# A change to a kernel

A Trainium2 kernel in raw Bass. Each change is traced through the code before it is run; then its result is given, and at the end why.

## The inputs

From the reference program:

~~~python
kernel_name = 'mk_metaformer_d1_conv_nhwc1024_r4_0f139f'
~~~

The reference program's inputs, by name, type and shape:

~~~text
x: float32 [8, 16, 16, 256]
L0_conv_Wq: float32 [256, 256]
L0_conv_bq: float32 [256]
L0_conv_Wk: float32 [256, 256]
L0_conv_bk: float32 [256]
L0_conv_Wv: float32 [256, 256]
L0_conv_bv: float32 [256]
L0_conv_Wo: float32 [256, 256]
L0_conv_bo: float32 [256]
L0_conv_sigma: float32 [1]
L0_ffn_wg: float32 [256, 8]
L0_ffn_w1: float32 [8, 256, 1024]
L0_ffn_w2: float32 [8, 1024, 256]
~~~

## The kernel

This version passes the check below. Parts that the changes do not touch are left out, as marked.

~~~python
import numpy as np
from contextlib import ExitStack
import concourse.bass as bass
from concourse import mybir
B, HH, WW, D = 8, 16, 16, 256
TB = HH * WW
N = B * TB
P = 128
DC = D // P
NT = N // P
E, F = 8, 1024
CAP = N // E
FC = F // P
EPS_C, EPS_T = 1e-6, 1e-5
EXTRA = E + 2
COL_LOGIT, COL_MEAN, COL_TOK = D, D + E, D + E + 1
VW = D + EXTRA
RW = E * VW
# ... lines 19 to 25 stand in the diff
def shape_constants():
    p = np.arange(P)
    k = np.arange(P)
    kk = np.arange(TB)
    same_row = (p[:, None] // WW) == (k[None, :] // WW)
    dist_row = np.where(same_row, (p[:, None] % WW - k[None, :] % WW) ** 2, 0)
    same_col = (p[:, None] % WW) == (kk[None, :] % WW)
    dist_col = [np.where(same_col, ((t * P + p[:, None]) // WW - kk[None, :] // WW) ** 2, 0) for t in range(TB // P)]
    upper = k[:, None] <= k[None, :]
    rank = np.tile(E - np.arange(E), (P, 2))
    off_row, off_col = np.where(same_row, 0, OFF), np.where(same_col, 0, OFF)
    base = np.where(p[:, None] == 0, np.arange(E) / E - 1.0, 0.0)
    table = np.concatenate([E * upper, dist_row, off_row, *dist_col, off_col, rank, base], 1).astype(np.float32)
    table = (table.view(np.uint32) >> 16).astype(np.uint16)
    ident = np.eye(P, dtype=np.float32)
    token = np.arange(NT)[None, :] * P + p[:, None]
    place = np.broadcast_to(E * np.arange(CAP), (P, CAP))
    token = np.concatenate([token, place], 1).astype(np.float32)
    return np.ascontiguousarray(table), ident, np.ascontiguousarray(token)
TABLE_W = 3 * P + 3 * TB + 3 * E
def wait_apart(eng, sem, value, passed):
    wait(eng, sem, value)
    eng.sem_inc(passed, 1)
def wait(eng, sem, value):
    if isinstance(value, int) and value <= 0:
        return
    eng.wait_ge(sem, value)
class Chain:
    def __init__(self, eng, sem):
        self.eng, self.sem, self.n = eng, sem, 0
    def mark(self, instruction):
        instruction.then_inc(self.sem, 1)
        self.n += 1
    def done(self, instruction=None):
        if instruction is not None:
            self.mark(instruction)
        self.eng.wait_ge(self.sem, self.n)
def build(nc, x, Wq, bq, Wk, bk, Wv, bv, Wo, bo, sigma, wg, w1, w2, tables_in, eye, tokens, slots, out):
    f32, f32r, bf16, i32, u32 = mybir.dt.float32, mybir.dt.float32r, mybir.dt.bfloat16, mybir.dt.int32, mybir.dt.uint32
    ALU, ACT, AX = mybir.AluOpType, mybir.ActivationFunctionType, mybir.AxisListType
    ctx = ExitStack()
    with ctx:
        def sb(name, shape, dt=f32):
            return ctx.enter_context(nc.sbuf_tensor(name, shape, dt))
        def bank(name):
            return ctx.enter_context(nc.psum_tensor(name, [P, 512], f32))
        def sem(name):
            return ctx.enter_context(nc.semaphore(name))
        table_in = sb("table_in", [P, TABLE_W], mybir.dt.uint16)
        table = table_in[:, :].bitcast(bf16)
        upper, dist_row, off_row = (table[:, n * P:(n + 1) * P] for n in range(3))
        dist_col, off_col = table[:, 3 * P:3 * P + 2 * TB], table[:, 3 * P + 2 * TB:3 * P + 3 * TB]
        rank = table[:, 3 * P + 3 * TB:TABLE_W - E].rearrange("p (a b) -> p a b", a=2)
        base = table[:, TABLE_W - E:TABLE_W]
        ident_sb = sb("ident", [P, P])
        ident = ident_sb[:, :]
        token = sb("token", [P, NT])
        ones = sb("ones", [P, P], bf16)
# ... lines 84 to 91 stand in the diff
        wg_sb = sb("wg_sb", [P, DC, E])
        sigma_sb = sb("sigma_sb", [1, 1])
        decay = sb("decay", [P, 2])
        mask_row, mask_col = sb("mask_row", [P, P]), sb("mask_col", [P, 2 * TB])
        a_high, a_low = (sb(f"a_{n}", [P, DC, D], f32r) for n in ("high", "low"))
        woT = sb("woT", [P, DC, VW])
        m_high, m_low = (sb(f"m_{n}", [P, DC, MW], f32r) for n in ("high", "low"))
        wgc = sb("wgc", [P, DC, EXTRA])
        ow = sb("ow", [P, EXTRA])
        qbias = sb("qbias", [P, DC])
        obias = sb("obias", [P, D])
        scrap = sb("scrap", [P, 1])
        minus_half = sb("minus_half", [P, NT])
        sl_sb = sb("sl", [P, NT * VW])
        sl = sl_sb[:, :].rearrange("p (t r) -> p t r", t=NT)
        x_sb = sl_sb[:, 0:NT * D].rearrange("p (t d) -> p t d", t=NT)
        stats = sb("stats", [P, NT, 6])
        mean_var = sb("mean_var", [P, NT, 2])
        var_eps, minus_mean, rstd, nmr, std = (sb(n, [P, NT]) for n in ("var_eps", "minus_mean", "rstd", "nmr", "std"))
        xn = sb("xn", [P, 2, D])
        xb = [sb(f"xb{j}", [P, 2, VW]) for j in range(3)]
        xT_high, xT_low = ([sb(f"xT_{n}{j}", [P, DC, TB], f32r) for j in range(2)] for n in ("high", "low"))
        qT_high, qT_low = (sb(f"qT_{n}", [P, DC, TB], f32r) for n in ("high", "low"))
        v_sb = [sb(f"v_sb{j}", [P, 2, MW]) for j in range(2)]
        s_row, s_col = sb("s_row", [P, 2, P]), sb("s_col", [P, 2, TB])
        ntop = sb("ntop", [P, 2, 2])
        e_row, e_col = sb("e_row", [P, 2, P]), sb("e_col", [P, 2, TB])
        esum, einv = ([sb(f"{n}{j}", [P, 4]) for j in range(2)] for n in ("esum", "einv"))
        ratio = sb("ratio", [P, 2])
        pT = sb("pT", [P, 2, TB])
        row = [sb(f"row{j}", [P, 2, VW]) for j in range(2)]
        row_last, slot_last = sb("row_last", [P, 2, VW]), sb("slot_last", [P, 2], i32)
        lmax, rmax = sb("lmax", [P, 2]), sb("rmax", [P, 2])
        ranked = sb("ranked", [P, 2, E])
        chosen = sb("chosen", [P, 2, E], bf16)
        both = sb("both", [P, E], bf16)
        before = [sb(f"before{j}", [P, E], bf16) for j in range(2)]
        counted = sb("counted", [P, 2, E])
        place_of = [sb(f"place_of{j}", [P, 2]) for j in range(2)]
        slot = [sb(f"slot{j}", [P, 2], i32) for j in range(2)]
        empty = sb("empty", [P, VW])
        ss_g, var_g, rstd_g, gsum, share_g, gate_g = (sb(n, [P, NT]) for n in ("ss_g", "var_g", "rstd_g", "gsum", "share_g", "gate_g"))
        exp_g = [sb(f"exp_g{j}", [P, 2, E]) for j in range(2)]
        xs = [sb(f"xs{j}", [P, 2, D]) for j in range(2)]
        xg_high, xg_low = ([sb(f"xg_{n}{j}", [P, DC, CAP], f32r) for j in range(2)] for n in ("high", "low"))
        w1_high, w1_low = ([sb(f"w1_{n}{j}", [P, DC, F], f32r) for j in range(2)] for n in ("high", "low"))
        w2_high, w2_low = ([sb(f"w2_{n}{j}", [P, FC, D], f32r) for j in range(2)] for n in ("high", "low"))
        h_high, h_low = ([sb(f"h_{n}{j}", [P, FC, CAP], f32r) for j in range(2)] for n in ("high", "low"))
        y = [sb(f"y{j}", [P, 2, D]) for j in range(2)]
# ... lines 141 to 147 stand in the diff
            return ctx.enter_context(nc.psum_tensor(name, [P, 2, 512], f32))
        def halves(a):
            return a.rearrange("p (a b) -> p a b", a=2)
        bank_xT, bank_q, bank_s, bank_pT = (bank(f"bank_{n}") for n in ("xT", "q", "s", "pT"))
        ps_xT, ps_q, ps_s, ps_pT = (halves(b[:, :]) for b in (bank_xT, bank_q, bank_s, bank_pT))
        ps_v, ps_o = two_banks("banks_v"), two_banks("banks_o")
        ps_count, ps_count_late = (halves(a) for a in (ps_v[:, 0, MW:MW + 2 * E], bank_xT[:, 0:2 * E]))
        ps_x0 = [ps_q[:, 0, :], ps_s[:, 0, :]]
# ... lines 156 to 162 stand in the diff
        ps_y = [halves(ps_v[:, 1, :]), ps_pT]
        ps_gT = [halves(ps_o[:, j, :]) for j in range(2)]
        ps_y_last = [ps_gT[0][:, 0, :], ps_y[1][:, 1, :]]
# ... lines 166 to 172 stand in the diff
        w1_high_ready, w1_split, w2_high_ready = (sem(n) for n in ("w1_high_ready", "w1_split", "w2_high_ready"))
        w2_low_ready = [sem(f"w2_low_ready{h}") for h in range(2)]
        row_free, y_free = sem("row_free"), sem("y_free")
        slots_in = [sem(f"slots_in{j}") for j in range(4)]
        x2_stored, x2_stored_last = [sem(f"x2_stored{j}") for j in range(2)], sem("x2_stored_last")
        row_sent, row_sent_last = [sem(f"row_sent{j}") for j in range(2)], sem("row_sent_last")
        y_sent = [sem(f"y_sent{j}") for j in range(2)]
        slots_empty, empty_ready = sem("slots_empty"), sem("empty_ready")
        ones_ready = sem("ones_ready")
        wide_ready = sem("wide_ready")
        setup_step = sem("setup_step")
        fold_a, fold_wo, fold_m = sem("fold_a"), sem("fold_wo"), sem("fold_m")
        qbias_made, wgsum_made, wo_wgc_made, obias_made = (sem(n) for n in ("qbias_made", "wgsum_made", "wo_wgc_made", "obias_made"))
        a_high_ready, a_ready, wo_ready, m_high_ready, m_ready, b_ready = (sem(n) for n in (
            "a_high_ready", "a_ready", "wo_ready", "m_high_ready", "m_ready", "b_ready"))
        gate_m_high_ready = sem("gate_m_high_ready")
        wgc_ready, wo_wgc_ready, qbias_ready = sem("wgc_ready"), sem("wo_wgc_ready"), sem("qbias_ready")
        var_ready, rstd_ready, nmr_ready, std_ready = (sem(n) for n in ("var_ready", "rstd_ready", "nmr_ready", "std_ready"))
        xn_ready, xb_ready = sem("xn_ready"), sem("xb_ready")
        xT_made, xT_high_ready, xT_ready = sem("xT_made"), sem("xT_high_ready"), sem("xT_ready")
        q_made, q_high_ready, q_ready = sem("q_made"), sem("q_high_ready"), sem("q_ready")
        s_made, top_ready = sem("s_made"), sem("top_ready")
        v_made, v_ready, pre_ready = sem("v_made"), sem("v_ready"), sem("pre_ready")
        e_ready, u_ready = sem("e_ready"), sem("u_ready")
        pT_made, pT_ready = sem("pT_made"), sem("pT_ready")
        o_made, x2_ready = sem("o_made"), sem("x2_ready")
        before_ready = sem("before_ready")
        chosen_ready, count_made, count_read, slot_ready = (sem(n) for n in ("chosen_ready", "count_made", "count_read", "slot_ready"))
# ... lines 201 to 225 left out
        def x_group(i):
            return next(g for g, (a, b) in enumerate(X_GROUPS) if a <= 2 * i < b)
# ... lines 228 to 233 left out
        def onehots(eng, n, which=range(2)):
            for t in which:
# ... lines 236 to 248 left out
        def _(sp):
# ... lines 250 to 255 left out
            sp.dma_start(ident_sb[:, :], eye).then_inc(eye_in, 16)
# ... lines 257 to 267 left out
            for e in range(E):
                sp.dma_start(slots_view[:, e, :, :], empty[:, None, :].to_broadcast([P, 2, VW])).then_inc(slots_empty, 16)
            sp.wait_ge(m_ready, 1)
# ... lines 271 to 293 left out
            sp.wait_ge(row_sent_last, 32)
            def load_slots(e, group):
                sp.dma_start(sl[:, tiles(e), :], slots_view[:, e, :, :]).then_inc(slots_in[group], 16)
            load_slots(1, 1)
            sp.wait_ge(xs0_ready, 2)
            load_slots(0, 0)
            load_slots(2, 2)
            def load_w2(e, h):
                sp.wait_ge(w2_low_ready[h], e)
                sp.dma_start(w2_in_sb[:, w2_half[h], :], w2_view[e][:, w2_half[h], :]).then_inc(w2_in[h], 16)
            load_w2(1, 1)
            load_w2(1, 0)
            for e in range(3, E):
                load_slots(e, 3)
            sp.sem_inc(y_free, 2)
            for e in range(2, E):
                if e < E - 1:
                    sp.wait_ge(w1_split, e + 1)
                    sp.dma_start(w1_in_sb[:, :, :], w1_view[e + 1]).then_inc(w1_in, 16)
                load_w2(e, 0)
                load_w2(e, 1)
                sp.wait_ge(y_sent[e % 2], 32 * (e // 2))
                sp.sem_inc(y_free, 1)
            for j in range(2):
                sp.wait_ge(y_sent[j], 32 * (E // 2))
        @block.gpsimd
        def _(pool):
# ... lines 321 to 327 stand in the diff
                a, b = X_GROUPS[g]
                pool.wait_ge(var_ready, g + 1)
                nc.gpsimd.tensor_tensor(rstd[:, a:b], var_eps[:, a:b], minus_half[:, a:b], ALU.pow).then_inc(rstd_ready, 1)
                pool.wait_ge(rstd_ready, g + 1)
                nc.gpsimd.tensor_tensor(nmr[:, a:b], minus_mean[:, a:b], rstd[:, a:b], ALU.mult).then_inc(nmr_ready, 1)
# ... lines 333 to 344 stand in the diff
                return nc.gpsimd.tensor_tensor(w1_low[0][:, c, :], w1_in_sb[:, c, :], w1_high[0][:, c, :].bitcast(f32), ALU.subtract)
            first_w1_low(0)
            first_w1_low(1).then_inc(w1_split, 1)
            first_rstd(3)
            pre = Chain(pool, pre_step)
            def pre_residual(i):
                j, rows = i % 2, xb[i % 3]
                own = rows[:, :, COL_LOGIT:COL_LOGIT + E]
                pool.wait_ge(v_ready, i + 1)
                pool.wait_ge(std_ready, x_group(i) + 1)
                wait(pool, x2_ready, 2 * (i - 2))
                pre.mark(nc.gpsimd.tensor_tensor(own, v_sb[j][:, :, VW:MW], std[:, tiles(i)].unsqueeze(2).to_broadcast([P, 2, E]), ALU.mult))
                nc.gpsimd.tensor_tensor(rows[:, :, COL_MEAN], minus_mean[:, tiles(i)], ow[:, E:E + 1].to_broadcast([P, 2]), ALU.add)
                nc.gpsimd.tensor_copy(rows[:, :, COL_TOK], token[:, tiles(i)])
                pre.done()
                nc.gpsimd.tensor_tensor(own, own, ow[:, None, 0:E].to_broadcast([P, 2, E]), ALU.add).then_inc(pre_ready, 1)
            def x_and_bias(i):
                wait(pool, x2_ready, 2 * (i - 2))
                nc.gpsimd.tensor_tensor(xb[i % 3][:, :, 0:D], x_sb[:, tiles(i), :],
                                        obias[:, None, :].to_broadcast([P, 2, D]), ALU.add).then_inc(xb_ready, 1)
            def scatter_rows(i):
                wait_apart(pool, slot_ready, i + 1, pool_passed)
                for t in range(2):
                    nc.gpsimd.indirect_dma_start(
                        slot_rows, bass.IndirectOffsetOnAxis(ap=slot_of(i)[:, t:t + 1].bitcast(u32), axis=0),
                        row_of(i)[:, t, :], None, bounds_check=E * N - 1, oob_is_err=False).then_inc(
                            row_sent_last if i == B - 1 else row_sent[i % 2], 16)
# ... lines 372 to 383 left out
            first_rstd(4)
            pool.wait_ge(slots_empty, 16 * E)
            for i in range(2, B - 1):
# ... lines 387 to 389 left out
                if i == 3:
                    first_rstd(5)
# ... lines 392 to 411 left out
            def split_w2(e, parts):
                for n, h in enumerate(parts):
# ... lines 414 to 450 left out
        def _(pe):
# ... lines 452 to 475 left out
            def transpose_x(i):
                pe.wait_ge(xn_ready, i + 1)
                wait(pe, xT_ready, i)
                for t in range(2):
                    for c in range(DC):
                        step = nc.tensor.transpose(ps_xT[:, c, t * P:(t + 1) * P], xn[:, t, c * P:(c + 1) * P], ident)
                step.then_inc(xT_made, 1)
            def query(i):
                j = i % 2
                pe.wait_ge(xT_high_ready, i + 1)
                wait(pe, q_ready, i)
                for d in range(DC):
                    step = three_passes(ps_q[:, d, :], [(a_high[:, c, chunk[d]], a_low[:, c, chunk[d]]) for c in range(DC)],
                                        [(xT_high[j][:, c, :], xT_low[j][:, c, :]) for c in range(DC)],
                                        before_last=(lambda: pe.wait_ge(xT_ready, i + 1)) if d == 0 else None)
                step.then_inc(q_made, 1)
            def scores(i):
                j = i % 2
                pe.wait_ge(q_high_ready, i + 1)
                wait(pe, top_ready, 4 * i)
                for t in range(2):
                    three_passes(scores_of(i, t), [(qT_high[:, c, chunk[t]], qT_low[:, c, chunk[t]]) for c in range(DC)],
                                 [(xT_high[j][:, c, :], xT_low[j][:, c, :]) for c in range(DC)], last="stationary",
                                 before_last=(lambda: pe.wait_ge(q_ready, i + 1)) if t == 0 else None).then_inc(s_made, 1)
            def values(i, which=range(2)):
                j = i % 2
                wait(pe, v_ready, i)
                if 0 in which:
                    wait(pe, count_read, i - 1)
                for t in which:
                    step = three_passes(ps_v[:, t, 0:MW], [(xT_high[j][:, c, chunk[t]], xT_low[j][:, c, chunk[t]]) for c in range(DC)],
                                        [(m_high[:, c, :], m_low[:, c, :]) for c in range(DC)])
# ... lines 508 to 510 left out
                for t in range(2):
                    pe.wait_ge(u_ready, 2 * i + t + 1)
                    for c in range(2):
                        step = nc.tensor.transpose(pT_of(i, t)[:, c, t * P:(t + 1) * P], e_col[:, t, c * P:(c + 1) * P], ident)
                    step.then_inc(pT_made, 1)
            def attention_out(i, t):
                pe.wait_ge(pT_ready, 2 * i + (t + 1 if i == B - 1 else 2))
                pe.wait_ge(v_ready, i + 1)
                wait(pe, x2_ready, 2 * (i - 1) + t + 1)
                if i == 0:
                    pe.wait_ge(b_ready, 1)
                for c in range(2):
                    step = nc.tensor.matmul(ps_o[:, t, 0:VW], pT[:, c, t * P:(t + 1) * P], v_sb[i % 2][:, c, 0:VW], start=c == 0, stop=c == 1)
                step.then_inc(o_made, 1)
            def counts(i):
                pe.wait_ge(chosen_ready, i + 1)
                wait(pe, before_ready, i)
                wait(pe, count_read, i)
                if i < EARLY:
                    pe.wait_ge(v_ready, i + 2)
                ps, b = count_of(i), before[i % 2]
                nc.tensor.matmul(ps[:, 0, :], upper, chosen[:, 0, :], start=True, stop=False)
                nc.tensor.matmul(ps[:, 0, :], ones[:, :], b[:, :], start=False, stop=True)
                nc.tensor.matmul(ps[:, 1, :], upper, chosen[:, 1, :], start=True, stop=False)
                nc.tensor.matmul(ps[:, 1, :], ones[:, :], chosen[:, 0, :], start=False, stop=False)
                nc.tensor.matmul(ps[:, 1, :], ones[:, :], b[:, :], start=False, stop=True).then_inc(count_made, 1)
            def fold_logits():
                for d in range(DC):
# ... lines 539 to 544 stand in the diff
                for d in range(DC):
                    step = product(ps_v[:, d, 0:VW], wv_sb, woT, chunk[d], whole)
                step.then_inc(fold_m, 1)
            def fold_biases():
                pe.wait_ge(wide_ready, 1)
                for c in range(DC):
                    nc.tensor.matmul(ps_o[:, 1, 0:VW], bv_wide[:, c, :], woT[:, c, :], start=c == 0, stop=False)
                for c in range(DC):
                    step = nc.tensor.matmul(ps_ow, bo_wide[:, c, :], wgc[:, c, :], start=False, stop=c == DC - 1)
                step.then_inc(obias_made, 1)
            def keep_warm(n, place=ps_xT):
                for _ in range(n):
                    nc.tensor.matmul(place[:, 0, 0:P], ones_wide[:, :], ones_wide[:, :], start=True, stop=True)
            pe.wait_ge(ones_ready, 1)
            keep_warm(WARM_UP)
            for c in range(DC):
                pe.wait_ge(weights_in[c], 32)
                for d in range(DC):
# ... lines 563 to 582 stand in the diff
            for c in range(DC):
# ... lines 584 to 593 stand in the diff
            pe.wait_ge(m_ready, 1)
            values(0)
            for i in range(1, B - 1):
                transpose_x(i + 1)
                scores(i)
                transpose_prob(i - 1)
                query(i + 1)
                if i > 1:
                    counts(i - 2)
                attention_out(i - 1, 0)
                attention_out(i - 1, 1)
                values(i)
            scores(B - 1)
            counts(B - 3)
            transpose_prob(B - 2)
            values(B - 1, [1])
            attention_out(B - 2, 0)
            values(B - 1, [0])
            attention_out(B - 2, 1)
            transpose_prob(B - 1)
            attention_out(B - 1, 0)
            counts(B - 2)
            attention_out(B - 1, 1)
            def dispatch(n, t, c):
                pe.wait_ge(xn2_ready, 2 * n + t + 1)
                pe.wait_ge(onehot_ready[t], n + 1)
                nc.tensor.matmul(ps_x0[c], xn2[n][:, t, chunk[c]], onehot[n][:, t, :], start=n == t == 0, stop=False)
            def dispatch_low(t, c):
# ... lines 622 to 691 left out
        def _(act):
# ... lines 693 to 696 left out
            act.dma_start(wo_sb, matrix(Wo)).then_inc(wo_in, 16)
# ... lines 698 to 705 left out
            nc.scalar.activation(scrap[:, :], ones_wide[:, 0:1], ACT.Exp)
            def transposed_x(i):
                act.wait_ge(xT_made, i + 1)
                nc.scalar.activation(xT_high[i % 2][:, :, :], ps_xT, ACT.Copy).then_inc(xT_high_ready, 1)
            def query(i):
                act.wait_ge(q_made, i + 1)
                for d in range(DC):
                    step = nc.scalar.activation(qT_high[:, d, :], ps_q[:, d, :], ACT.Identity, bias=qbias[:, d:d + 1])
                step.then_inc(q_high_ready, 1)
            def transposed_prob(i):
                wait(act, o_made, 2 * i)
                act.wait_ge(pT_made, 2 * i + 2)
                nc.scalar.activation(pT[:, :, :], ps_pT, ACT.Copy).then_inc(pT_ready, 2)
            def transposed_prob_tile(i, t):
# ... lines 720 to 722 left out
                nc.scalar.activation(pT[:, :, own], pT_of(i, t)[:, :, own], ACT.Copy).then_inc(pT_ready, 1)
            def exponentials(i):
                j = i % 2
                wait(act, pT_made, 2 * i)
                for t in range(2):
                    act.wait_ge(top_ready, 4 * i + 2 * t + 2)
                    nc.scalar.activation(e_col[:, t, :], s_col[:, t, :], ACT.Exp, bias=ntop[:, t, 0:1], scale=-1.0, accum_out=esum[j][:, t:t + 1])
                    nc.scalar.activation(e_row[:, t, :], s_row[:, t, :], ACT.Exp, bias=ntop[:, t, 1:2], scale=-1.0,
                                         accum_out=esum[j][:, 2 + t:3 + t]).then_inc(e_ready, 1)
            def values(i):
                act.wait_ge(v_made, 2 * i + 2)
                wait(act, pre_ready, i - 1)
                nc.scalar.activation(v_sb[i % 2][:, :, :], ps_v[:, :, 0:MW], ACT.Copy).then_inc(v_ready, 1)
            def second_w1_high(n):
                c, part = w1_piece(n)
                act.wait_ge(w1_in, 32)
                nc.scalar.activation(w1_high[1][:, c, part], w1_in_sb[:, c, part], ACT.Copy).then_inc(w1_high_ready, 1)
            def split_w1(e, which=range(2)):
                act.wait_ge(w1_in, 16 * (e + 1))
                for c in which:
                    nc.scalar.activation(w1_high[e % 2][:, c, :], w1_in_sb[:, c, :], ACT.Copy).then_inc(w1_high_ready, 1)
            def split_w2(e, which=range(2)):
                for h in which:
                    act.wait_ge(w2_in[h], 16 * (e + 1))
                    nc.scalar.activation(w2_high[e % 2][:, w2_half[h], :], w2_in_sb[:, w2_half[h], :], ACT.Copy).then_inc(w2_high_ready, 1)
            for d in range(DC):
                act.wait_ge(fold_a, d + 1)
                nc.scalar.activation(a_high[:, d, :], ps_a[d], ACT.Copy, scale=-1.0).then_inc(a_high_ready, 1)
            normalised_x(0)
# ... lines 752 to 770 stand in the diff
                if i + 2 < B:
                    normalised_x(i + 2)
                transposed_prob(i - 1)
                exponentials(i)
                query(i + 1)
                if i + 1 in W1_TURNS:
                    second_w1_high(i + 1 - W1_TURNS[0])
                if i == B - 2:
                    split_w2(0, which=[0])
                values(i)
            split_w2(0, which=[1])
            transposed_prob(B - 2)
            exponentials(B - 1)
            values(B - 1)
            for t in range(2):
                transposed_prob_tile(B - 1, t)
            def centred(rows, target, t):
                return nc.scalar.activation(target[:, t, :], rows[:, t, 0:D], ACT.Identity, bias=rows[:, t, COL_MEAN:COL_MEAN + 1])
            act.wait_ge(xT_made, B)
            for n, rows in enumerate((row[0], row_last)):
                for t in range(2):
                    act.wait_ge(x2_ready, 2 * (B - 2 + n) + t + 1)
                    centred(rows, xn2[n], t).then_inc(xn2_ready, 1)
            act.dma_start(out_view[:, tiles(B - 1), :], row_last[:, :, 0:D]).then_inc(x2_stored_last, 16)
            act.wait_ge(early_in, 16)
            for t in range(2):
                centred(sl_early, xs[0], t).then_inc(xs0_ready, 1)
# ... lines 798 to 821 left out
            split_w1(2)
# ... lines 823 to 832 left out
            for e in range(1, E - 1):
                hidden(e + 1, [0, 1, 2])
                if e + 2 < E:
                    split_w1(e + 2, [0])
                hidden(e + 1, [3])
                if e + 2 < E:
                    gathered_T(e + 2)
                    split_w1(e + 2, [1])
# ... lines 841 to 848 left out
        def _(dve):
            setup = Chain(dve, setup_step)
            nc.vector.memset(ones_wide[:, :], 1.0).then_inc(ones_ready, 1)
# ... lines 852 to 870 left out
            def first_sums(g):
                dve.wait_ge(x_in[g], 16)
                for i in range(*X_GROUPS[g]):
                    setup.mark(nc.vector.bn_stats(stats[:, i, :], x_sb[:, i, :]))
            def first_means(g):
                setup.done()
                for i in range(*X_GROUPS[g]):
                    setup.mark(nc.vector.bn_aggr(mean_var[:, i, :], stats[:, i, :]))
                first_shares(g)
            def low_part(low, exact, high):
                return nc.vector.tensor_tensor(low, exact, high.bitcast(f32), ALU.subtract)
            def x_low(i):
                dve.wait_ge(xT_high_ready, i + 1)
                low_part(xT_low[i % 2][:, :, :], ps_xT, xT_high[i % 2][:, :, :]).then_inc(xT_ready, 1)
            def query_low(i):
                dve.wait_ge(q_high_ready, i + 1)
                for d in range(DC):
                    step = nc.vector.scalar_tensor_tensor(qT_low[:, d, :], ps_q[:, d, :], qbias[:, d:d + 1],
                                                          qT_high[:, d, :].bitcast(f32), ALU.add, ALU.subtract)
                step.then_inc(q_ready, 1)
            def masks():
                dve.wait_ge(const_in, 16)
                setup.mark(nc.vector.tensor_copy(before[0][:, :], base))
                setup.mark(nc.vector.tensor_tensor(decay[:, 0:1], sigma_cols, sigma_cols, ALU.mult))
                setup.done()
                setup.done(nc.vector.reciprocal(decay[:, 1:2], decay[:, 0:1]))
                setup.done(nc.vector.tensor_scalar(decay[:, 0:1], decay[:, 1:2], 0.5, None, ALU.mult))
                setup.mark(nc.vector.scalar_tensor_tensor(mask_row[:, :], dist_row, decay[:, 0:1], off_row, ALU.mult, ALU.add))
# ... lines 899 to 927 stand in the diff
            def bias_rows():
                dve.wait_ge(obias_made, 1)
                setup.mark(nc.vector.tensor_copy(ow[:, :], ps_ow))
                nc.vector.tensor_tensor(obias[:, :], ps_obias, bo_sb[:, :], ALU.add).then_inc(b_ready, 1)
            def maxima(i, t):
                wait_apart(dve, s_made, 2 * i + (t + 1 if i == B - 1 else 2), dve_passed)
                nc.vector.tensor_tensor_reduce(
                    out=s_col[:, t, :], in0=scores_of(i, t), in1=mask_col[:, t * TB:(t + 1) * TB], scale=1.0,
                    scalar=3e38, op0=ALU.add, op1=ALU.min, accum_out=ntop[:, t, 0:1]).then_inc(top_ready, 1)
                nc.vector.tensor_tensor_reduce(
                    out=s_row[:, t, :], in0=scores_of(i, t)[:, t * P:(t + 1) * P], in1=mask_row[:, :], scale=1.0,
                    scalar=3e38, op0=ALU.add, op1=ALU.min, accum_out=ntop[:, t, 1:2]).then_inc(top_ready, 1)
            attn = Chain(dve, attn_step)
            def weights(i, t):
                j = i % 2
                if i == B - 1:
                    dve.wait_ge(e_ready, 2 * i + t + 1)
                    attn.done(nc.vector.reciprocal(einv[j][:, t::2], esum[j][:, t::2]))
                    attn.done(nc.vector.tensor_tensor(ratio[:, t:t + 1], esum[j][:, t:t + 1], einv[j][:, 2 + t:3 + t], ALU.mult))
                elif t == 0:
                    dve.wait_ge(e_ready, 2 * i + 2)
                    attn.done(nc.vector.reciprocal(einv[j][:, :], esum[j][:, :]))
                    attn.done(nc.vector.tensor_tensor(ratio[:, :], esum[j][:, 0:2], einv[j][:, 2:4], ALU.mult))
                own = e_col[:, t, t * P:(t + 1) * P]
                nc.vector.scalar_tensor_tensor(own, e_row[:, t, :], ratio[:, t:t + 1], own, ALU.mult, ALU.add).then_inc(u_ready, 1)
            def wide(a):
                return a.unsqueeze(2).to_broadcast([P, 2, E])
            def residual(i, t):
# ... lines 956 to 962 left out
                nc.vector.scalar_tensor_tensor(row_of(i)[:, t, :], ps_o[:, t, 0:VW], einv[j][:, t:t + 1], xb[i % 3][:, t, :],
# ... lines 964 to 976 left out
            def place(i):
# ... lines 978 to 982 left out
                    nc.vector.tensor_tensor(before[1 - j][:, :], before[j][:, :], both[:, :], ALU.add).then_inc(before_ready, 1)
                dve.wait_ge(count_read, i + 1)
                step = nc.vector.tensor_reduce(place_of[j][:, :], counted[:, :, :], axis=AX.X, op=ALU.add)
                if i < EARLY:
                    route.done(step)
                else:
                    step.then_inc(place_ready, 1)
            def to_slot(i):
                nc.vector.tensor_copy(slot_of(i)[:, :], place_of[i % 2][:, :]).then_inc(slot_ready, 1)
            def turn(i):
                x_low(i + 1)
                maxima(i, 0)
                maxima(i, 1)
                if i == 1:
                    first_norm(4)
                elif i == 2:
                    dve.wait_ge(x_in[5], 16)
                    first_stats(12, 14)
                elif i == 3:
                    first_stats(14, 16)
                    first_shares(5)
                if i > 1:
                    place(i - 2)
                    to_slot(i - 2)
                weights(i, 0)
                weights(i, 1)
                query_low(i + 1)
# ... lines 1010 to 1021 stand in the diff
            query_low(1)
            weights(0, 0)
            weights(0, 1)
            for i in range(1, B - 1):
                turn(i)
            maxima(B - 1, 0)
            place(B - 3)
            to_slot(B - 3)
            maxima(B - 1, 1)
            weights(B - 1, 0)
            residual(B - 2, 0)
            weights(B - 1, 1)
            residual(B - 2, 1)
            choose(B - 2)
            residual(B - 1, 0)
            place(B - 2)
            dve.wait_ge(place_in, 16)
            dve.wait_ge(place_ready, 1)
            onehots(nc.vector, 0, [0])
            residual(B - 1, 1)
            choose(B - 1)
            def last_low(t):
                dve.wait_ge(xn2_ready, 3 + t)
                nc.vector.scalar_tensor_tensor(xn2_low[:, t, :], row_last[:, t, 0:D], row_last[:, t, COL_MEAN:COL_MEAN + 1],
                                               xn2[1][:, t, :].bitcast(f32), ALU.add, ALU.subtract).then_inc(xn2_low_ready, 1)
            last_low(0)
            place(B - 1)
# ... lines 1049 to 1066 left out
            def split_w1(e, which=range(DC)):
                for c in which:
                    dve.wait_ge(w1_high_ready, w1_high_count(e) + c + 1)
                    step = nc.vector.tensor_tensor(w1_low[e % 2][:, c, :], w1_in_sb[:, c, :], w1_high[e % 2][:, c, :].bitcast(f32), ALU.subtract)
                if c == DC - 1:
                    step.then_inc(w1_split, 1)
# ... lines 1073 to 1095 left out
            for c, high_ready in enumerate((gT_ready, x1_high_ready)):
# ... lines 1097 to 1101 left out
            split_w1(2, which=[0])
            gathered(1)
            split_w1(2, which=[1])
# ... lines 1105 to 1110 left out
            for e in range(1, E - 1):
# ... lines 1112 to 1114 left out
                if e + 2 < E:
                    split_w1(e + 2, which=[0])
                hidden_low(e + 1, [3])
                if e + 2 < E:
                    gathered_low(e + 2)
                    split_w1(e + 2, which=[1])
# ... lines 1121 to 1141 left out
~~~

## The check

Each version is built for the chip and then run in the instruction-level simulator with its race detector on. The run must end, and the outputs must be finite and agree with the reference within bounds. A version can fail by a data race, a semaphore race, a deadlock, NaN or inf, wrong values, a read of memory that it has not written, or a refusal by the build. The simulator fills memory that was never written with NaN and refuses most reads of bytes that still belong to an earlier tile.

## Change 1, to the kernel above

~~~diff
--- before.py
+++ after.py
@@ -19,7 +19,7 @@
 MW = VW + E
 NOWHERE = 2 * N
 X_GROUPS = ((0, 2), (2, 4), (4, 6), (6, 8), (8, 12), (12, NT))
-WARM_UP = 10
+WARM_UP, WARM_X = 8, 3
 EARLY = B - 2
 W1_TURNS = (3, 4, 5, 6)
 OFF = 1e30
@@ -84,8 +84,8 @@
         w1_in_sb, w2_in_sb = sb("w1_in_sb", [P, DC, F]), sb("w2_in_sb", [P, FC, D])
         wq_sb, wk_sb, wv_sb, wo_sb = (w2_in_sb[:, DC * n:DC * (n + 1), :] for n in range(4))
         bias_cols = sb("bias_cols", [P, 3 * DC + 1])
-        bq_cols, bv_cols, bo_cols = (bias_cols[:, DC * n:DC * (n + 1)] for n in range(3))
-        sigma_cols = bias_cols[:, 3 * DC:]
+        bv_cols, bo_cols = bias_cols[:, 0:DC], bias_cols[:, DC:2 * DC]
+        bq_cols, sigma_cols = bias_cols[:, 2 * DC + 1:], bias_cols[:, 2 * DC:2 * DC + 1]
         bv_wide, bo_wide = sb("bv_wide", [P, DC, P]), sb("bo_wide", [P, DC, P])
         ones_wide = sb("ones_wide", [P, P])
         bo_sb = sb("bo_sb", [P, D])
@@ -141,7 +141,7 @@
         goal = [sb(f"goal{j}", [P, 2], i32) for j in range(2)]
         xn2, onehot, sl_early = [xn, h_high[1][:, 0:2, :]], [y[0], h_high[1][:, 2:4, :]], sl[:, 0:2, :]
         xn2_low = h_low[1][:, 0:2, :]
-        bias_rows_in = pT[0:3 * DC, 0, 0:P]
+        bq_rows, bias_rows_in = pT[0:DC, 0, 0:P], pT[0:2 * DC, 1, 0:P]
         place_row = bv_wide[:, :, :].rearrange("p a b -> p (a b)")
         square_g = [[pT[:, 0, :], pT[:, 1, :]], [b[:, :, :].rearrange("p a b -> p (a b)") for b in (e_row, s_row)]]
         def two_banks(name):
@@ -156,7 +156,7 @@
         ps_a = [ps_q[:, 0, :], ps_s[:, 0, :]]
         ps_s_last = [ps_s[:, 0, :], ps_xT[:, 1, :]]
         ps_pT_last = [ps_pT, ps_q]
-        ps_bias, ps_sigma = ps_v[:, 0, 0:3 * DC], ps_v[:, 0, 3 * DC:3 * DC + 1]
+        ps_bias, ps_sigma, ps_bq = ps_v[:, 0, 0:2 * DC], ps_v[:, 0, 2 * DC:2 * DC + 1], ps_v[:, 1, 0:DC]
         ps_wgsum, ps_qbias, ps_obias, ps_ow = bank_pT[:, 0:E], ps_o[:, 1, MW:MW + DC], ps_o[:, 1, 0:D], ps_o[:, 1, D:VW]
         ps_wo_wgc = ps_o[:, 0, 0:DC * EXTRA].rearrange("p (a b) -> p a b", a=DC)
         ps_h = [ps_xT, ps_q, ps_s, halves(ps_v[:, 0, :])]
@@ -166,7 +166,8 @@
         const_in, eye_in, wv_in, wg_in, token_in = (sem(n) for n in (
             "const_in", "eye_in", "wv_in", "wg_in", "token_in"))
         weights_in = [sem(f"weights_in{c}") for c in range(DC)]
-        biases_in, rows_in, wo_in = sem("biases_in"), sem("rows_in"), sem("wo_in")
+        biases_in, bq_in, rows_in, wo_in = (sem(n) for n in ("biases_in", "bq_in", "rows_in", "wo_in"))
+        bq_turned, bq_cols_ready = sem("bq_turned"), sem("bq_cols_ready")
         biases_turned, bias_cols_ready, xn0_half_ready = sem("biases_turned"), sem("bias_cols_ready"), sem("xn0_half_ready")
         x_in = [sem(f"x_in{j}") for j in range(len(X_GROUPS))]
         w1_in, w2_in = sem("w1_in"), [sem(f"w2_in{h}") for h in range(2)]
@@ -321,7 +322,8 @@
             nc.gpsimd.memset(empty[:, :], 0.0).then_inc(token_ready, 1)
             pool.wait_ge(token_ready, 1)
             nc.gpsimd.memset(empty[:, COL_TOK:COL_TOK + 1], float(NOWHERE)).then_inc(empty_ready, 1)
-            for n, b in enumerate((bq, bv, bo)):
+            nc.gpsimd.dma_start(bq_rows, bq.rearrange("(c p) -> c p", p=P)).then_inc(bq_in, 16)
+            for n, b in enumerate((bv, bo)):
                 nc.gpsimd.dma_start(bias_rows_in[DC * n:DC * (n + 1), :], b.rearrange("(c p) -> c p", p=P)).then_inc(biases_in, 16)
             nc.gpsimd.dma_start(sigma_sb[:, :], sigma[None, :]).then_inc(biases_in, 16)
             def first_rstd(g):
@@ -333,12 +335,12 @@
                 nc.gpsimd.tensor_tensor(std[:, a:b], var_eps[:, a:b], rstd[:, a:b], ALU.mult).then_inc(std_ready, 1)
             first_rstd(0)
             nc.gpsimd.dma_start(bo_sb[:, :], bo[None, :].to_broadcast([P, D])).then_inc(rows_in, 16)
+            first_rstd(1)
             pool.wait_ge(bias_cols_ready, 1)
             bv_cols_wide, bo_cols_wide = (b.unsqueeze(2).to_broadcast([P, DC, P]) for b in (bv_cols, bo_cols))
             nc.gpsimd.tensor_tensor(bv_wide[:, :, :], bv_cols_wide, bv_cols_wide, ALU.add)
             nc.gpsimd.tensor_tensor(bo_wide[:, :, :], bo_cols_wide, ones_wide[:, :].unsqueeze(1).to_broadcast([P, DC, P]),
                                     ALU.mult).then_inc(wide_ready, 1)
-            first_rstd(1)
             first_rstd(2)
             def first_w1_low(c):
                 pool.wait_ge(w1_high_ready, c + 1)
@@ -539,6 +541,7 @@
                     step = product(ps_wo_wgc[:, d, :], wo_sb, wgc, chunk[d], whole)
                 step.then_inc(wo_wgc_made, 1)
             def fold_values():
+                pe.wait_ge(bias_cols_ready, 1)
                 pe.wait_ge(wo_ready, 1)
                 pe.wait_ge(wo_wgc_ready, 1)
                 pe.wait_ge(wv_in, 16)
@@ -563,20 +566,22 @@
                     step = nc.tensor.matmul(ps_a[d], wq_sb[:, c, chunk[d]], wk_sb[:, c, :], start=c == 0, stop=c == DC - 1)
                     if c == DC - 1:
                         step.then_inc(fold_a, 1)
-            pe.wait_ge(biases_in, 64)
-            nc.tensor.matmul(ps_sigma, ones_wide[0:1, :], sigma_sb[:, :], start=True, stop=True)
-            pe.wait_ge(eye_in, 16)
-            nc.tensor.transpose(ps_bias, bias_rows_in, ident_sb[0:3 * DC, 0:3 * DC]).then_inc(biases_turned, 1)
             pe.wait_ge(wg_in, 16)
             for c in range(DC):
                 step = nc.tensor.matmul(ps_wgsum, ones_wide[:, :], wg_sb[:, c, :], start=c == 0, stop=c == DC - 1)
             step.then_inc(wgsum_made, 1)
-            pe.wait_ge(bias_cols_ready, 1)
+            pe.wait_ge(eye_in, 16)
+            pe.wait_ge(bq_in, 16)
+            nc.tensor.transpose(ps_bq, bq_rows, ident_sb[0:DC, 0:DC]).then_inc(bq_turned, 1)
+            keep_warm(WARM_X)
+            pe.wait_ge(xn0_half_ready, 1)
+            transpose_x(0)
+            pe.wait_ge(bq_cols_ready, 1)
             for d in range(DC):
                 step = product(ps_qbias[:, d:d + 1], wk_sb, bq_cols.unsqueeze(2), chunk[d], whole)
             step.then_inc(qbias_made, 1)
-            pe.wait_ge(xn0_half_ready, 1)
-            transpose_x(0)
+            pe.wait_ge(a_ready, 1)
+            query(0)
             pe.wait_ge(wo_in, 16)
             pe.wait_ge(wgc_ready, 1)
             fold_logits()
@@ -584,10 +589,11 @@
                 for m in range(DC):
                     step = nc.tensor.transpose(ps_pT[:, m, c * P:(c + 1) * P], wo_sb[:, c, m * P:(m + 1) * P], ident)
             step.then_inc(fold_wo, 1)
-            pe.wait_ge(a_ready, 1)
-            query(0)
+            pe.wait_ge(biases_in, 48)
+            nc.tensor.matmul(ps_sigma, ones_wide[0:1, :], sigma_sb[:, :], start=True, stop=True)
+            nc.tensor.transpose(ps_bias, bias_rows_in, ident_sb[0:2 * DC, 0:2 * DC]).then_inc(biases_turned, 1)
+            scores(0)
             fold_values()
-            scores(0)
             transpose_x(1)
             fold_biases()
             query(1)
@@ -752,19 +758,19 @@
             transposed_x(0)
             act.wait_ge(wgc_ready, 1)
             nc.scalar.activation(m_high[:, :, VW:MW], wgc[:, :, 0:E], ACT.Copy).then_inc(gate_m_high_ready, 1)
+            act.wait_ge(qbias_ready, 1)
+            query(0)
             act.wait_ge(fold_wo, 1)
             nc.scalar.activation(woT[:, :, 0:D], ps_pT, ACT.Copy).then_inc(wo_ready, 1)
             normalised_x(1)
-            act.wait_ge(qbias_ready, 1)
-            query(0)
             split_w1(0, which=[0])
             act.wait_ge(fold_m, 1)
             nc.scalar.activation(m_high[:, :, 0:VW], ps_v[:, :, 0:VW], ACT.Copy).then_inc(m_high_ready, 1)
-            split_w1(0, which=[1])
             transposed_x(1)
             normalised_x(2)
+            split_w1(0, which=[1])
+            query(1)
             exponentials(0)
-            query(1)
             values(0)
             for i in range(1, B - 1):
                 transposed_x(i + 1)
@@ -899,29 +905,31 @@
                 setup.mark(nc.vector.scalar_tensor_tensor(halves(mask_col[:, :]), halves(dist_col), decay[:, 0:1],
                                                           off_col.unsqueeze(1).to_broadcast([P, 2, TB]), ALU.mult, ALU.add))
             first_norm(0)
-            dve.wait_ge(biases_turned, 1)
-            nc.vector.tensor_copy(bias_cols[:, :], ps_v[:, 0, 0:3 * DC + 1]).then_inc(bias_cols_ready, 1)
-            first_sums(1)
             dve.wait_ge(wgsum_made, 1)
             setup.done(nc.vector.scalar_tensor_tensor(wgc[:, :, 0:E], ps_wgsum.unsqueeze(1).to_broadcast([P, DC, E]), -1.0 / D,
                                                       wg_sb[:, :, :], ALU.mult, ALU.add))
             dve.sem_inc(wgc_ready, 1)
+            dve.wait_ge(bq_turned, 1)
+            nc.vector.tensor_copy(bq_cols, ps_bq).then_inc(bq_cols_ready, 1)
             dve.wait_ge(rstd_ready, 1)
             nc.vector.tensor_scalar(xn[:, 0, :], x_sb[:, 0, :], minus_mean[:, 0:1], rstd[:, 0:1], ALU.add, ALU.mult).then_inc(xn0_half_ready, 1)
             dve.wait_ge(a_high_ready, DC)
             for d in range(DC):
                 step = nc.vector.scalar_tensor_tensor(a_low[:, d, :], ps_a[d], -1.0, a_high[:, d, :].bitcast(f32), ALU.mult, ALU.subtract)
             step.then_inc(a_ready, 1)
+            x_low(0)
             dve.wait_ge(qbias_made, 1)
             nc.vector.tensor_scalar(qbias[:, :], ps_qbias, -1.0, None, ALU.mult).then_inc(qbias_ready, 1)
+            first_sums(1)
             first_means(1)
-            x_low(0)
+            query_low(0)
             dve.wait_ge(wo_wgc_made, 1)
             nc.vector.tensor_copy(woT[:, :, D:VW], ps_wo_wgc).then_inc(wo_wgc_ready, 1)
+            dve.wait_ge(biases_turned, 1)
+            nc.vector.tensor_copy(bias_cols[:, 0:2 * DC + 1], ps_v[:, 0, 0:2 * DC + 1]).then_inc(bias_cols_ready, 1)
             dve.wait_ge(bias_cols_ready, 1)
             masks()
             first_sums(2)
-            query_low(0)
             first_means(2)
             dve.wait_ge(gate_m_high_ready, 1)
             low_part(m_low[:, :, VW:MW], wgc[:, :, 0:E], m_high[:, :, VW:MW])
@@ -1010,12 +1018,12 @@
                 residual(i - 1, 0)
                 residual(i - 1, 1)
                 choose(i - 1)
-            dve.wait_ge(m_high_ready, 1)
-            low_part(m_low[:, :, 0:VW], ps_v[:, :, 0:VW], m_high[:, :, 0:VW]).then_inc(m_ready, 1)
             setup.done()
             maxima(0, 0)
             maxima(0, 1)
             x_low(1)
+            dve.wait_ge(m_high_ready, 1)
+            low_part(m_low[:, :, 0:VW], ps_v[:, :, 0:VW], m_high[:, :, 0:VW]).then_inc(m_ready, 1)
             dve.wait_ge(rows_in, 16)
             bias_rows()
             first_norm(3)
~~~

### Trace

1. Hunks in order.
- `WARM_UP` becomes 8 and `WARM_X` 3 is new.
- `bias_cols` is repacked: bv 0:2, bo 2:4, sigma 4:5, bq 5:7.
- SBUF staging: `bq_rows` is pT[0:2,0,0:128] and `bias_rows_in` is pT[0:4,1,0:128].
- PSUM: `ps_bias` is v bank 0 cols 0:4, `ps_sigma` col 4, `ps_bq` v bank 1 cols 0:2.
- New semaphores: `bq_in`, `bq_turned`, `bq_cols_ready`.
- Pool: bq has its own DMA and semaphore, and `first_rstd(1)` moves ahead of the `bias_cols_ready` wait.
- PE: `fold_values` waits `bias_cols_ready`. The bq transpose, warm matmuls and `transpose_x(0)` come before qbias, `query(0)` comes before `fold_logits`, and the sigma matmul, the bias transpose and `scores(0)` come before `fold_values`.
- ACT: `query(0)` goes before woT, `split_w1(0,[1])` after `normalised_x(2)`, `query(1)` before `exponentials(0)`.
- DVE: reordered to match; the `m_low` main part follows `x_low(1)`.

2. Shapes, with DC=2. `bias_cols` is 7 wide and `bias_cols[:, 2 * DC + 1:]` is 5:7, two columns. The bulk copy writes `bias_cols[:, 0:2 * DC + 1]` from `ps_v[:, 0, 0:2 * DC + 1]`, 5 to 5, in the order bv, bo, sigma. `tensor_copy(bq_cols, ps_bq)` is [128,2] to [128,2]. No byte is shared and every column has a writer. The transposes take [2,128] with a 2x2 identity and [4,128] with a 4x4 identity, all starting at partition 0. VectorE reads PSUM, which the Trainium skill allows.

3. DMA counts. `biases_in` gets bv, bo and sigma: 3*16=48, matching `pe.wait_ge(biases_in, 48)`. `bq_in` gets 16. The loop `for n, b in enumerate((bv, bo))` writes partitions 0:2 and 2:4 of `bias_rows_in`. `eye_in` is waited before the first transpose, so all later uses of the identity on PE are covered.

4. Can pT be overwritten before PE reads the bias rows? The printed early writer is `transposed_prob(0)`, behind `pT_made` 2, which PE raises after `biases_turned`. It closes.

5. PSUM v banks. The skill says two engines on one bank and quadrant collide, whatever columns they touch. DVE reads v1 after `bq_turned`; meanwhile PE runs `keep_warm(WARM_X)` and `transpose_x(0)` in bank_xT, then waits `bq_cols_ready`. DVE reads v0 after `biases_turned`; PE runs `scores(0)` in bank_s, then `fold_values` starts with `pe.wait_ge(bias_cols_ready, 1)`. So both reads end before `fold_values` writes v0 and v1. Does the transpose after the sigma matmul damage column 4? `first_mm` clears bits, not data, and no later matmul accumulates there; sigma stays.

6. Bank pT: `ps_wgsum` is written, then read by DVE before `wgc_ready`. PE waits `pe.wait_ge(wgc_ready, 1)` before the Wo transposes into ps_pT. Bank order holds.

7. Banks q and s: `ps_a` lies in both. ACT copies both, DVE waits `a_high_ready` 2, then raises `a_ready`. PE now waits `a_ready` before `query(0)`, and `scores(0)` is later on PE. Bank q is next written by `query(1)` behind `wait(pe, q_ready, i)` with i=1, raised by `query_low(0)`, itself behind ACT's `q_high_ready`. No reader is left.

8. Bank o: qbias goes to o bank 1 cols from MW. DVE reads it before `qbias_ready`. `fold_logits` writes o bank 0, a different bank. `fold_biases` writes o bank 1; is DVE's read ordered before it? `qbias_ready` precedes ACT `query(0)`, which raises `q_high_ready`, which `scores(0)` waits for on PE before `fold_biases`. Ordered. The `ps_wo_wgc` read in bank 0 ends at `wo_wgc_ready`, awaited in `fold_values`.

9. Bank xT: `keep_warm` writes before `transpose_x(0)` on the same in-order engine, and no other engine has an earlier access in the printed lines. ACT copies after `xT_made` 1, `x_low(0)` waits `xT_high_ready`, and `transpose_x(1)` waits `xT_ready` 1.

10. Deadlock, first stretch. DVE: wgc needs `wgsum_made`; bq copy needs `bq_turned`; xn half needs `rstd_ready` 1 (pool's `first_rstd(0)`, unconditional on bias); a_low needs ACT; `x_low(0)` needs ACT's `transposed_x(0)`, which needs PE `transpose_x(0)`, which needs `xn0_half_ready` and ACT's normalised half. Those are already behind. DVE then waits `qbias_made`; PE needs `bq_cols_ready`, already raised. PE `query(0)` needs `a_ready` and `xT_ready` 1, both raised before that DVE wait. No cycle.

11. Second stretch. `query_low(0)` needs ACT `query(0)`: ACT needs `wgc_ready`, `qbias_ready`, `q_made`, all met. `fold_wo` now sits after it on ACT and PE raises it after `query(0)`. DVE then waits `wo_wgc_made` and `biases_turned`; PE reaches both before `scores(0)`, whose waits are `q_high_ready` and `q_ready` 1. `fold_values` needs woT from ACT (after `fold_wo`) and DVE's `bias_cols_ready`. It runs.

12. Pool: could `first_rstd(1)` before the bias wait block it? It needs `var_ready` 2 from `first_means(1)`, which DVE runs after `qbias_made`, needing nothing from pool beyond group 0 and the bq DMA, both issued earlier on pool. Pool then waits `bias_cols_ready`, makes the wide tiles, and `first_rstd(2)` needs `first_means(2)`, after `masks()`. `normalised_x(1)` uses tiles 2,3, group 1, so `nmr` for it no longer waits for `bias_cols_ready`. The body of `normalised_x` is left out.

13. Third stretch. ACT: `split_w1(0,[0])`, `fold_m`, m_high, `transposed_x(1)`, `normalised_x(2)` (tiles 4,5, group 2), `split_w1(0,[1])`, `query(1)`. Pool's `first_rstd(2)` precedes `first_w1_low(0)` and `(1)`, so the later split cannot lock against it; the w1 count still reaches 2. PE `query(1)` needs `xT_ready` 2; DVE gives `maxima(0)` (s_made 2, already raised), then `x_low(1)`, before `m_high_ready`. PE `fold_biases` needs `wide_ready`, reachable. DVE `bias_rows` waits `obias_made`, raised before `query(1)`.

14. ACT `query(1)` precedes `exponentials(0)`: does anything in `query(1)` need `e_ready`? PE `query(1)` waits only x and q semaphores. DVE runs `query_low(1)` before `weights(0,0)`, the same order. `m_ready` is raised after `x_low(1)` and PE waits for it only after `query(1)`; `values(0)` then overwrites v banks after both m_high and m_low have been read. A later `m_ready` only delays SP.

15. Setup chain: wgc uses `setup.done(...)`; `first_sums(1)` now directly precedes `first_means(1)`, whose `setup.done()` covers the stats. `masks()` reads sigma after DVE's own `bias_cols_ready` wait. Mask writes are covered by the `setup.done()` kept before `maxima(0, 0)`.

16. Weighing: every moved read keeps an ordering wait, and no cycle appears in the printed order. The riskiest new access is DVE's read of v bank 0 and `ps_bq` against `fold_values`; it is closed by `pe.wait_ge(bias_cols_ready, 1)` together with `pe.wait_ge(bq_cols_ready, 1)`. What remains is omitted lines, such as the body of `normalised_x`. The forecast is a pass.

Verdict before the run: it passes the check (chance of passing: 90 in 100).

### Result

The version passed the check. It also gave the right result on a Trainium2 chip.

## Why change 1 passed

A near version failed with a data race:

~~~text
PsumBankConflict: PSUM bank conflict (core 0): DVE READ(banks_v) and the earlier PE WRITE(banks_v) both use PSUM bank 5, partitions 0-31, and nothing orders them: the earlier instruction is PE instruction #18 and engine DVE is only synchronized with PE instructions through #15.
Prior Instruction I-566 :  PE Matmult out=[dt.float32@banks_v_set+640:[[1024, 128], [1, 128]]] in=[dt.float32@ones_wide_set:[[128, 128], [1, 128]], dt.float32@ones_wide_set:[[128, 128], [1, 128]]] start_tensor_calc=True stop_tensor_calc=True tile_size=(128, 128) tile_position=(0, 0) 
[cut]
~~~

From that version to this one:

~~~diff
--- before.py
+++ after.py
@@ -556,7 +556,7 @@
                     step = nc.tensor.matmul(ps_ow, bo_wide[:, c, :], wgc[:, c, :], start=False, stop=c == DC - 1)
                 step.then_inc(obias_made, 1)
-            def keep_warm(n, place=ps_v[:, 1, P:2 * P]):
+            def keep_warm(n, place=ps_xT):
                 for _ in range(n):
-                    nc.tensor.matmul(place, ones_wide[:, :], ones_wide[:, :], start=True, stop=True)
+                    nc.tensor.matmul(place[:, 0, 0:P], ones_wide[:, :], ones_wide[:, :], start=True, stop=True)
             pe.wait_ge(ones_ready, 1)
             keep_warm(WARM_UP)
~~~

The riskiest place is the gap the change opens on PE. The bq transpose raises `bq_turned`, then `keep_warm(WARM_X)` runs three matmuls, while DVE, released by `bq_turned`, reads `ps_bq` in `ps_v[:, 1, 0:DC]`. The wait `pe.wait_ge(bq_cols_ready, 1)` comes only afterwards. What keeps the gap safe is `def keep_warm(n, place=ps_xT)`: the warm matmuls write bank_xT, which has no earlier access by another engine in the printed lines.

The near version's default was `ps_v[:, 1, P:2 * P]`. Its message names a PE matmul on `ones_wide` writing at offset 640 = 512 + 128, the same bank as `ps_bq` but other columns. DVE was synchronized through PE #15, and the writer was #18. By the printed order, 8 warm-up, 4 `ps_a` and 2 `ps_wgsum` matmuls put the bq transpose at 15 and the added warm matmuls at 16 to 18. The reading DVE instruction is not named; it is likely `tensor_copy(bq_cols, ps_bq)`.

The deciding rule, in the message and the Trainium skill's PSUM page, is that two engines conflict by bank and quadrant, not by column. The other setup reads of banks_v are ordered: `bias_cols_ready` and `m_ready` are awaited before PE writes there again.

The trace in hindsight. Step 5 decided it: it placed `keep_warm(WARM_X)` in bank_xT while DVE reads v bank 1. Step 16 names `bq_cols_ready` as the closing line for `ps_bq`; that orders `fold_values`, but not the warm matmuls, which precede the wait.

Step 14 is false in "A later `m_ready` only delays SP": PE also runs `pe.wait_ge(m_ready, 1)` before `values(0)`, as the same step itself says, so PE can be delayed too. No deadlock follows.

Step 12 rests on `normalised_x`, whose body is left out; step 12 also leans on the unprinted `first_shares`, and step 5 on `scores_of`. The pass settles the doubt about an ordering fault there for the simulator; the chip run gave the right result.

To carry over. When filler matmuls are inserted between a PE result and PE's wait for its reader, check that they write a PSUM bank which no other engine is reading at that point; disjoint columns of the same bank and quadrant are not enough.
